# A change to a kernel

A Trainium2 kernel in Tile for eight cores. Each change is traced through the code before it is run; then its result is given, and at the end why.

## The inputs

From the reference program:

~~~python
kernel_name = 'mk_perceiver_d1_seqx_r2_fb670f'
~~~

The reference program's inputs, by name, type and shape, before any split over the cores:

~~~text
x: bfloat16 [8, 64, 512]
ctx_1024: bfloat16 [8, 1601, 512]
L0_xattn_Wq: bfloat16 [512, 512]
L0_xattn_bq: bfloat16 [512]
L0_xattn_Wk: bfloat16 [512, 512]
L0_xattn_bk: bfloat16 [512]
L0_xattn_Wv: bfloat16 [512, 512]
L0_xattn_bv: bfloat16 [512]
L0_attn_Wq: bfloat16 [512, 512]
L0_attn_Wk: bfloat16 [512, 512]
L0_attn_Wv: bfloat16 [512, 512]
L0_attn_gq: bfloat16 [32]
L0_attn_gk: bfloat16 [32]
L0_attn_Wo: bfloat16 [512, 512]
L0_attn_bo: bfloat16 [512]
L0_attn_ln_w: bfloat16 [512]
L0_attn_ln_b: bfloat16 [512]
L0_ffn_gate_w: bfloat16 [8, 512]
L0_ffn_w_gate: bfloat16 [8, 256, 512]
L0_ffn_w_up: bfloat16 [8, 256, 512]
L0_ffn_w_down: bfloat16 [8, 512, 256]
~~~

## The kernel

This version passes the check below. Parts that the changes do not touch are left out, as marked.

~~~python
import numpy as np
import concourse.tile as tile
from concourse import mybir
BF = mybir.dt.bfloat16
F32 = mybir.dt.float32
ACT = mybir.ActivationFunctionType
ALU = mybir.AluOpType
AX = mybir.AxisListType
_ALL = ("core_a", "core_b", "hbm")
D = 512
T = 64
LN_EPS = 1e-5
SCALE = 1.0 / float(np.sqrt(512.0))
GROUPS = [list(range(8))]
W = (7, 0, 0, 0, 0, 0, 5, 0, 7, 3, 1)
LN_EXP = "natural_log_exp_and_others"
def input_shard_spec():
    return {
        "x": (_ALL, None, None),
        "ctx_1024": (_ALL, None, None),
        "L0_ffn_w_gate": (_ALL, None, None),
        "L0_ffn_w_up": (_ALL, None, None),
        "L0_ffn_w_down": (_ALL, None, None),
    }
def kernel(tc: tile.TileContext, ins: dict, outs: list) -> None:
    nc = tc.nc
    PE, DVE, SC, GP, SP = nc.tensor, nc.vector, nc.scalar, nc.gpsimd, nc.sync
    mm = PE.matmul
    x_d = ins["x"][0]
    ctx_d = ins["ctx_1024"][0]
    with (
        tc.sbuf_pool(name="w", bufs=1) as wp,
        tc.sbuf_pool(name="s", bufs=1) as sp,
    ):
        xgu = [wp.tile([128, 8, 2, D], BF, name="xgu%d" % u) for u in range(2)]
        xwd = [wp.tile([128, 8, D], BF, name="xwd%d" % ic) for ic in range(2)]
        fin = sp.tile([128, 8, 256], BF, name="fin")
        EN = mybir.EngineType
        with (
            tc.collective(
                replica_groups=GROUPS, shared_outs=[xgu[0][:], xgu[1][:], xwd[0][:], xwd[1][:], fin[:]], sems=7, entry_for_body_only=False
            ) as cc,
            tc.manual_schedule(engines={EN.PE, EN.DVE, EN.Activation, EN.SP, EN.Pool}),
        ):
            SC.preload_act_table_set(LN_EXP)
            wz = wp.tile([128, 512], BF, name="wz")
            DVE.memset(wz[:], 0.0)
            identt = wp.tile([128, 128], BF, name="ident")
            ident = identt[:]
            GP.memset(ident, 0.0)
            GP.affine_select(
                out=ident, in_=ident, compare_op=ALU.not_equal, fill=1.0, base=0, pattern=[[-1, 128]], channel_multiplier=1
            )
            x_sb = wp.tile([T, D], BF, name="x_sb")
            def wload(key, name):
                t = wp.tile([128, 4, D], BF, name=name)
                SP.dma_start(out=t[:], in_=ins[key][:, :].rearrange("(c p) e -> p c e", p=128))
                return t
            wk_x = wload("L0_xattn_Wk", "wk_x")
            SP.dma_start(out=x_sb[:], in_=x_d)
            bq = wp.tile([1, D], BF, name="row_bq")
            SC.dma_start(out=bq[:], in_=ins["L0_xattn_bq"][:].unsqueeze(0))
            wq_x = wload("L0_xattn_Wq", "wq_x")
            ctxN = wp.tile([128, 12, D], BF, name="ctxN")
            ctx_v = ctx_d[0:1536, :].rearrange("(p j) d -> p j d", j=12)
            ctxL = wp.tile([34, 2, D], BF, name="ctxL")
# ... lines 67 to 72 left out
            wg_n = wp.tile([128, 2, D], BF, name="wg_n")
            SP.dma_start(out=wg_n[:], in_=ins["L0_ffn_w_gate"][0].rearrange("(c p) h -> p c h", p=128))
            wu_n = wp.tile([128, 2, D], BF, name="wu_n")
# ... lines 76 to 78 left out
            wd_n = wp.tile([128, 4, 256], BF, name="wd_n")
            SP.dma_start(out=wd_n[:], in_=ins["L0_ffn_w_down"][0].rearrange("(c p) i -> p c i", p=128))
            gw_n = wp.tile([8, D], BF, name="gw_n")
            SP.dma_start(out=gw_n[:], in_=ins["L0_ffn_gate_w"][:, :])
            wv_a = wload("L0_attn_Wv", "wv_a")
            wo_a = wload("L0_attn_Wo", "wo_a")
            lnr = wp.tile([16, 128], BF, name="lnr")
            for n, key in enumerate(("L0_attn_ln_b", "L0_attn_ln_w", "L0_xattn_bv", "L0_attn_bo")):
                GP.dma_start(out=lnr[4 * n : 4 * n + 4, :], in_=ins[key][:].rearrange("(c p) -> c p", p=128))
            gqk = wp.tile([32, 2], BF, name="gqk")
            GP.dma_start(out=gqk[:, 0:1], in_=ins["L0_attn_gq"][:].unsqueeze(1))
            GP.dma_start(out=gqk[:, 1:2], in_=ins["L0_attn_gk"][:].unsqueeze(1))
            brow = wp.tile([33, D], BF, name="brow")
            GP.memset(brow[:], 0.0)
            GP.dma_start(out=brow[0:1, :], in_=ins["L0_xattn_bv"][:].unsqueeze(0))
            GP.dma_start(out=brow[32:33, :], in_=ins["L0_attn_bo"][:].unsqueeze(0))
            swapt = wp.tile([128, 128], BF, name="swap")
            swap = swapt[:]
            blkt = wp.tile([128, 128], BF, name="blk")
            blk = blkt[:]
            stackt = wp.tile([128, 64], BF, name="stack")
            stack = stackt[:]
            rankt = wp.tile([128, 8], F32, name="rankw")
            rankw = rankt[:]
            tgtt = wp.tile([128, 4], F32, name="tgt")
# ... lines 104 to 106 left out
            def const(shape, dt, val, name, eng=DVE):
                t = wp.tile(shape, dt, name=name)
                eng.memset(t[:], val)
                return t
            epsc = const([128, 1], F32, LN_EPS, "epsc")
            eps2 = const([128, 1], F32, LN_EPS * LN_EPS, "eps2")
            mrow = const([128, 8], F32, 0.0, "mrow")
            lb = const([128, 1], F32, 10.0 * float(np.log(2.0)), "lb")
            sbias = const([128, 1], F32, 15.0 * 0.29514, "sbias")
            mhalf = const([128, 1], F32, -0.5, "mhalf")
            ones33 = const([33, T], BF, 0.0, "ones33")
            for r in (0, 32):
                DVE.memset(ones33[r : r + 1, :], 1.0)
            ones1 = ones33[0:1, :]
            onesM = const([128, 128], BF, 1.0 / 512.0, "onesM")
            neg1 = const([1, 34], BF, 0.0, "neg1", GP)
            GP.memset(neg1[:, 0:3], -60000.0)
            E = const([128, 4, 128], BF, 0.0, "E", GP)
            ET = wp.tile([128, 4, 128], BF, name="ET")
            gwT = wp.tile([128, 4, 8], BF, name="gwT")
# ... lines 127 to 137 left out
            lnb = wp.tile([128, 4], BF, name="lnb")
            wv_c = wp.tile([128, 4, D], BF, name="wv_c")
            wo_c = wp.tile([128, 4, D], BF, name="wo_c")
            scrap2 = wp.tile([128, D], BF, name="scrap2")
            scrap = wp.tile([128, D], BF, name="scrap")
            def row_mean(w, n, eng=None):
                p = w.shape[0]
                if eng is not None:
                    eng.tensor_scalar(
                        scrap2[0:p, :], w, 1.0 / 512.0, 0.0, op0=ALU.mult, op1=ALU.add, accum_out=mrow[0:p, n : n + 1]
                    )
                    return
                SC.activation(scrap[0:p, :], w, ACT.Copy, scale=1.0 / 512.0, accum_out=mrow[0:p, n : n + 1])
            def centre(out, w, n, eng):
                p = w.shape[0]
                eng.tensor_scalar(out, w, mrow[0:p, n : n + 1], None, op0=ALU.subtract)
            def evac(out, in_, eng):
                if eng == "v":
                    return DVE.tensor_copy(out, in_)
                return SC.copy(out, in_)
            wgu = wp.tile([128, 4, D], BF, name="wgu")
            wd = wp.tile([128, 2, D], BF, name="wd")
# ... lines 160 to 163 left out
            ):
                junk = pb.tile([128, D], F32, name="junk")
                def warm(n, cols=512):
                    for _ in range(n):
                        mm(junk[:, 0:cols], wz[:, 0:128], wz[:, 0:cols], start=True, stop=True)
                warm(W[0])
                wkT = wp.tile([128, 4, D], BF, name="wkT")
                wkp = []
                for ep in range(2):
                    ps = ptr.tile([128, 2, 4, 128], BF, name="tr")
# ... lines 174 to 178 left out
                st = sp.tile([T, 6], F32, name="ln0_st")
                mv0 = sp.tile([T, 2], F32, name="ln0_mv")
                DVE.bn_stats(out=st[:], in_=x_sb[:])
                DVE.bn_aggr(out=mv0[:], in_=st[:])
                r0 = sp.tile([T, 1], F32, name="r0")
                SC.activation(r0[:], mv0[:, 1:2], ACT.Ln, bias=epsc[0:T, :])
                SC.activation(r0[:], r0[:], ACT.Exp, scale=-0.5)
                x0c = sp.tile([T, D], BF, name="x0c")
                DVE.tensor_scalar(x0c[:], x_sb[:], mv0[:, 0:1], None, op0=ALU.subtract)
                xtp = pa.tile([128, 4, T], BF, name="a")
                for c in range(4):
                    PE.transpose(xtp[:, c, :], x0c[:, c * 128 : (c + 1) * 128], id64)
                xT = sp.tile([128, 4, T], BF, name="xT")
                xn = sp.tile([T, D], BF, name="xn")
# ... lines 193 to 197 left out
                ps = ptr.tile([128, 4, T], BF, name="tr")
                for c in range(4):
                    PE.transpose(ps[:, c, :], xn[:, c * 128 : (c + 1) * 128], id64)
                xnT = sp.tile([128, 4, T], BF, name="xnT")
                evac(xnT[:], ps[:], "v")
                NB = (512, 290)
                ctxT = [wp.tile([128, 4, 2, NB[g]], BF, name="ctxT%d" % g) for g in range(2)]
                m16 = sp.tile([128, 2], BF, name="m16")
                nm = sp.tile([128, 2], F32, name="nm")
                lsum = sp.tile([128, 2], F32, name="lsum")
                O = [sp.tile([128, D], BF, name="O%d" % g) for g in range(2)]
                swg = sp.tile([128, 2, T], BF, name="swg")
                wgt = sp.tile([128, 2], F32, name="wgt")
                P = [sp.tile([128, NB[g]], BF, name="P%d" % g) for g in range(2)]
                PT = [sp.tile([128, 4 - g, 128], BF, name="PT%d" % g) for g in range(2)]
                Ls = {}
                opss = {}
                def ctx_tr(g, jj, eng):
                    j0 = 8 * g + 2 * jj
                    ps = ptr.tile([128, 2, 4, 128], BF, name="tr")
                    for j in range(2):
                        for dc in range(4):
                            PE.transpose(ps[:, j, dc, :], ctxN[:, j0 + j, dc * 128 : (dc + 1) * 128], ident)
                    h, p0 = (jj // 2, (jj % 2) * 256) if g == 0 else (jj, 0)
                    dst = ctxT[g][:, :, h, p0 : p0 + 256].rearrange("p c (j s) -> p j c s", j=2)
                    evac(dst, ps[:], eng)
                qps = pa.tile([128, 4, T], F32, name="a")
                for m in range(4):
                    sl = slice(m * 128, (m + 1) * 128)
                    for k in range(4):
                        mm(qps[:, m, :], wq_x[:, k, sl], xnT[:, k, :], start=m == 0 and k == 0, stop=False)
                for m in range(4):
                    mm(qps[:, m, :], bq[:, m * 128 : (m + 1) * 128], ones1, start=False, stop=m == 3)
                qT = sp.tile([128, 4, T], BF, name="qT")
                evac(qT[:], qps[:], "v")
                ctx_tr(0, 0, "s")
                q2ps = pa.tile([128, 4, T], F32, name="a")
                warm(W[2], 256)
                for k in range(4):
                    for m in range(4):
                        sl = slice(m * 128, (m + 1) * 128)
                        mm(
                            q2ps[:, m, :], wkT[:, k, sl], qT[:, k, :], start=k == 0 and m == 0, stop=k == 3 and m == 3
                        )
                q2T = sp.tile([128, 4, T], BF, name="q2T")
                evac(q2T[:], q2ps[:], "v")
                def tail_tr(eng):
                    ps = ptr.tile([128, 2, 4, 34], BF, name="tr")
                    for h in range(2):
                        for dc in range(4):
                            PE.transpose(ps[:, h, dc, :], ctxL[:, h, dc * 128 : (dc + 1) * 128], ident[0:34, 0:34])
                    evac(ctxT[1][:, :, :, 256:290].rearrange("p c h s -> p h c s"), ps[:], eng)
                def logits(g):
                    n = NB[g]
                    L = pb.tile([128, D], F32, name="L%d" % g)
                    Ls[g] = L
                    for k in range(4):
                        for h in range(2):
                            tail = g == 1 and h == 1
                            mm(
                                L[64 * h : 64 * h + 64, 0:n],
                                q2T[:, k, :],
                                ctxT[g][:, k, h, :],
                                start=k == 0,
                                stop=k == 3 and not tail,
                            )
                            if tail and k == 3:
                                mm(L[64:128, 256:290], ones1, neg1[:], start=False, stop=True)
                def soft(g):
                    L = Ls[g][:, 0 : NB[g]]
                    DVE.tensor_reduce(m16[:, g : g + 1], L, axis=AX.X, op=ALU.max)
                    DVE.tensor_single_scalar(nm[:, g : g + 1], m16[:, g : g + 1], -SCALE, op=ALU.mult)
                    SC.activation(
                        P[g][:], L, ACT.Exp, bias=nm[:, g : g + 1], scale=SCALE, accum_out=lsum[:, g : g + 1]
                    )
                def ptrans(g):
                    nj, nf = 4 - g, NB[g] // 128
                    ps = pb.tile([128, nj, 128], BF, name="junk") if g else ptr.tile([128, nj, 128], BF, name="tr")
                    for j in range(nf):
                        PE.transpose(ps[:, j, :], P[g][:, j * 128 : (j + 1) * 128], ident)
                    if g == 1:
                        PE.transpose(ps[0:34, 2, :], P[1][:, 256:290], ident)
                        DVE.tensor_copy(PT[1][0:34, 2, :], ps[0:34, 2, :])
                    DVE.tensor_copy(PT[g][:, 0:nf, :], ps[:, 0:nf, :])
                def pv(g, halves):
                    nj, w = 4 - g, D // halves
                    opss[g] = [
                        pb.tile([128, w], F32, name="O0p" if g == 0 else "L%d" % u) for u in range(halves)
                    ]
                    for u in range(halves):
                        for j in range(nj):
                            for h in range(2):
                                cs = slice(u * w, (u + 1) * w)
                                if g == 0:
                                    lhs, rhs = PT[0][:, j, 64 * h : 64 * h + 64], ctxN[:, 4 * h + j, cs]
                                elif j < 2:
                                    lhs, rhs = PT[1][:, j, 64 * h : 64 * h + 64], ctxN[:, 8 + 2 * h + j, cs]
                                else:
                                    lhs, rhs = PT[1][0:34, 2, 64 * h : 64 * h + 64], ctxL[:, h, cs]
                                mm(
                                    opss[g][u][64 * h : 64 * h + 64, :], lhs, rhs, start=j == 0, stop=j == nj - 1
                                )
# ... lines 300 to 303 left out
                lps = pa.tile([128, 16], BF, name="a")
                PE.transpose(lps[:], lnr[:], ident[0:16, 0:16])
                lnc = wp.tile([128, 4], F32, name="lnc")
                DVE.tensor_copy(lnc[:], lps[:, 4:8])
                DVE.tensor_copy(lnb[:], lps[:, 0:4])
                bcb = wp.tile([128, 8], BF, name="bcb")
# ... lines 310 to 312 left out
                R4 = wp.tile([32, 4, 32], BF, name="R4")
                GP.tensor_copy(R4[:], ident[0:32, 0:32].unsqueeze(1).to_broadcast([32, 4, 32]))
                Jf = wp.tile([128, 128], F32, name="Jf")
# ... lines 316 to 318 left out
                def wgu_tr(n):
                    w = (wg_n, wu_n)[n]
                    ps = ptr.tile([128, 4, 2, 128], BF, name="tr")
                    for hc in range(4):
                        for ic in range(2):
                            PE.transpose(ps[:, hc, ic, :], w[:, ic, hc * 128 : (hc + 1) * 128], ident)
                    return lambda: evac(
                        wgu[:, :, n * 256 : (n + 1) * 256], ps[:].rearrange("p a b c -> p a (b c)"), "s"
                    )
# ... lines 328 to 333 left out
                mx = sp.tile([128, 1], BF, name="mx")
                DVE.tensor_tensor(mx[:], m16[:, 0:1], m16[:, 1:2], op=ALU.max)
                oth = pa.tile([128, 16], F32, name="a")
# ... lines 337 to 339 left out
                Mx = sp.tile([128, 1], F32, name="Mx")
                DVE.tensor_tensor(Mx[:], oth[:, 0:1], mx[:], op=ALU.max)
                nM = sp.tile([128, 1], F32, name="nM")
                DVE.tensor_single_scalar(nM[:], Mx[:], -SCALE, op=ALU.mult)
                ah = sp.tile([128, 2], F32, name="ah")
                SC.activation(ah[:], m16[:], ACT.Exp, bias=nM[:], scale=SCALE)
                gqk32 = wp.tile([128, 2], F32, name="gqk32")
                DVE.tensor_copy(gqk32[:], oth[:, 2:4])
                bm = wp.tile([128, 2], F32, name="bm")
                DVE.tensor_reduce(bm[:], oth[:, 8:16].rearrange("p (n c) -> p n c", n=2), axis=AX.X, op=ALU.add)
                bcol = wp.tile([128, 2, 4], F32, name="bcol")
                GP.tensor_tensor(
                    bcol[:],
                    bcb[:].rearrange("p (n c) -> p n c", n=2),
                    bm[:].unsqueeze(2).to_broadcast([128, 2, 4]),
                    op=ALU.subtract,
                )
                xTb = sp.tile([128, 4, T], BF, name="xTb")
                GP.tensor_tensor(xTb[:], xT[:], bcol[:, 0, :].unsqueeze(2).to_broadcast([128, 4, T]), op=ALU.add)
                GQ = wp.tile([128, 128], BF, name="GQ")
                GP.tensor_scalar(GQ[:], blk, gqk32[:, 0:1], None, op0=ALU.mult)
                GK = wp.tile([128, 4], BF, name="GK")
                GP.tensor_scalar(
                    GK[:], blk.rearrange("p (j d) -> p j d", j=4)[:, :, 0], gqk32[:, 1:2], None, op0=ALU.mult
                )
                ptrans(0)
                ptrans(1)
                al = sp.tile([128, 2], F32, name="al")
# ... lines 368 to 371 left out
                lt = pa.tile([128, 2], F32, name="a")
                mm(lt[:], Jf[:], al[:], start=True, stop=True)
                row_mean(wv_x[:, 2, :], 2, DVE)
                row_mean(wv_x[:, 3, :], 3, DVE)
                pv(1, 2)
                SC.copy(O[0][:], opss[0][0][:])
                lr = sp.tile([128, 1], F32, name="lr")
                DVE.tensor_reduce(lr[:], lt[:], axis=AX.X, op=ALU.add)
                centre(wv_c[:, 0, :], wv_x[:, 0, :], 0, DVE)
                DVE.reciprocal(lr[:], lr[:])
                centre(wv_c[:, 1, :], wv_x[:, 1, :], 1, DVE)
                DVE.tensor_scalar(wgt[:], ah[:], lr[:], None, op0=ALU.mult)
                evac(O[1][:, 0:256], opss[1][0][:], "s")
                for g in range(2):
                    DVE.tensor_scalar(swg[:, g, :], stack, wgt[:, g : g + 1], None, op0=ALU.mult)
                evac(O[1][:, 256:512], opss[1][1][:], "s")
                centre(wv_c[:, 2, :], wv_x[:, 2, :], 2, DVE)
                centre(wv_c[:, 3, :], wv_x[:, 3, :], 3, DVE)
                x1p = []
                def x1_own(u):
                    t = pb.tile([128, 2, T], F32, name="O0p" if u == 0 else "L1")
                    x1p.append(t)
                    mm(t[:], ident, xTb[:, 2 * u : 2 * u + 2, :], start=True, stop=False)
                x1_own(0)
                bps = pb.tile([128, 8], F32, name="junk")
# ... lines 397 to 409 left out
                oT = sp.tile([128, 4, T], BF, name="oT")
                for u in range(2):
                    otp = pa.tile([128, 2, T], F32, name="a") if u else ptr.tile([128, 2, T], F32, name="tr")
# ... lines 413 to 424 left out
                etp = ptr.tile([128, 544], BF, name="tr")
# ... lines 426 to 436 left out
                xs = sp.tile([128, 4, T], BF, name="xs")
                x1sq = sp.tile([128, 4, T], BF, name="x1sq")
                xcb = sp.tile([128, 4, T], BF, name="xcb")
# ... lines 440 to 445 left out
                xco = sp.tile([128, 4, T], BF, name="xco")
# ... lines 447 to 453 left out
            for u in range(2):
                inc_gu = cc.remote_dma_broadcast_einops(
                    xgu[u][:], wgu[:, 2 * u : 2 * u + 2, :], remote_sem=cc.sems[5 * u], repeat="R p k f -> S p R k f"
                )
                cc.wait_inc(cc.sems[5 * u], inc_gu, acquire=[xgu[u][:]])
            with (
                tc.psum_pool(name="t2", bufs=2) as ptr,
                tc.psum_pool(name="a2", bufs=2) as pa,
                tc.psum_pool(name="b2", bufs=1) as pb,
            ):
                big = pb.tile([128, 4, D], F32, name="big")
                def warm(n, dst):
                    for _ in range(n):
                        mm(dst, wz[:, 0:128], wz[:, 0 : dst.shape[1]], start=True, stop=True)
                eps_ = ptr.tile([128, T], F32, name="tr")
                qkp = [pa.tile([128, 2, 2, T], F32, name="a") for _ in range(2)]
                def qk_main(a, ns=(0, 1)):
                    for n in ns:
                        for h in range(2):
                            sl = slice((2 * a + h) * 128, (2 * a + h + 1) * 128)
                            for k in range(4):
                                first = h == 0 and n == 0 and k == 0
                                mm(
                                    qkp[a][:, h, n, :], (wq_a, wk_a)[n][:, k, sl], xs[:, k, :], start=first, stop=False
                                )
                def x1t_own():
                    for c in range(2):
                        cs = slice(256 * c, 256 * c + 256)
                        mm(x1tp[64 * c : 64 * c + 64, :], id64, x_sb[:, cs], start=True, stop=False)
                    for c in range(2):
                        cs = slice(256 * c, 256 * c + 256)
                        mm(x1tp[64 * c : 64 * c + 64, :], ones33[:], brow[:, cs], start=False, stop=False)
                def x1t_attn(ks):
                    for k in ks:
                        for c in range(2):
                            cs = slice(256 * c, 256 * c + 256)
                            mm(x1tp[64 * c : 64 * c + 64, :], oT[:, k, :], wv_x[:, k, cs], start=False, stop=k == 3)
                qk_main(0, (0,))
                for k in range(4):
                    mm(eps_[:], onesM[:], x1sq[:, k, :], start=k == 0, stop=k == 3)
                qk_main(0, (1,))
                qk_main(1)
                lv = sp.tile([128, T], F32, name="lv")
                SC.activation(lv[:], eps_[:], ACT.Ln, scale=1.0 + LN_EPS, bias=eps2[:])
                sd = sp.tile([128, T], BF, name="sd")
                SC.activation(sd[:], lv[:], ACT.Exp, scale=0.5)
                vq = sp.tile([128, T], F32, name="vq")
                DVE.tensor_scalar(vq[:], eps_[:], 1.0 + LN_EPS, LN_EPS * LN_EPS, op0=ALU.mult, op1=ALU.add)
                for k in (2, 3):
                    row_mean(wo_a[:, k, :], 4 + k, DVE)
                    centre(wo_c[:, k, :], wo_a[:, k, :], 4 + k, GP)
                for a in range(2):
                    for h in range(2):
                        for n in range(2):
                            mm(
                                qkp[a][:, h, n, :],
                                ET[64 * a : 64 * a + 64, 2 * h + n, :],
                                sd[64 * a : 64 * a + 64, :],
                                start=False,
                                stop=h == 1 and n == 1,
                            )
                flat = [qkp[a][:].rearrange("p a b c -> p (a b c)") for a in range(2)]
                sqs = [sp.tile([128, 4 * T], BF, name="sq%d" % a) for a in range(2)]
                rv = sp.tile([128, T], F32, name="rv")
                SC.activation(rv[:], eps_[:], ACT.Ln, bias=epsc[:])
                for a in range(2):
                    SC.activation(sqs[a][:], flat[a], ACT.Square)
                SC.activation(rv[:], rv[:], ACT.Exp, scale=-0.5)
                row_mean(wo_a[:, 0, :], 4)
                rns = []
                qks = []
                wdp = ptr.tile([128, 2, 4, 128], BF, name="tr")
                for hc in range(4):
                    for ic in range(2):
                        PE.transpose(wdp[:, ic, hc, :], wd_n[:, hc, ic * 128 : (ic + 1) * 128], ident)
                for ic in range(2):
                    evac(wd[:, ic, :], wdp[:, ic].rearrange("p b c -> p (b c)"), "v")
                for a in range(2):
                    ssp = ptr.tile([128, 4 * T], F32, name="tr")
                    warm(W[4 + a], ssp[:])
                    mm(ssp[:], blk, sqs[a][:], start=True, stop=True)
                    rn = sp.tile([128, 4 * T], F32, name="rn%d" % a)
                    rns.append(rn)
                    DVE.scalar_tensor_tensor(
                        rn[:].rearrange("p (a t) -> p a t", a=4),
                        vq[:].unsqueeze(1).to_broadcast([128, 4, T]),
                        1e-24,
                        ssp[:].rearrange("p (a t) -> p a t", a=4),
# ... lines 542 to 544 left out
                for a in range(2):
                    SC.activation(rns[a][:], rns[a][:], ACT.Ln, scale=float(2.0**20))
                    SC.activation(rns[a][:], rns[a][:], ACT.Exp, scale=-0.5, bias=lb[:])
                x1t = sp.tile([128, 256], F32, name="x1t")
                xv = sp.tile([128, 4, T], BF, name="xv")
                DVE.tensor_tensor(xv[:], xcb[:], rv[:].unsqueeze(1).to_broadcast([128, 4, T]), op=ALU.mult)
                def norm(a):
                    qk = sp.tile([128, 2, 2, T], BF, name="qk%d" % a)
                    DVE.tensor_tensor(qk[:].rearrange("p a b c -> p (a b c)"), flat[a], rns[a][:], op=ALU.mult)
                    qks.append(qk)
                norm(0)
                norm(1)
                for ic in range(2):
                    inc_wd = cc.remote_dma_broadcast_einops(
                        xwd[ic][:], wd[:, ic, :], remote_sem=cc.sems[1 + ic], repeat="R p f -> S p R f"
                    )
                    cc.wait_inc(cc.sems[1 + ic], inc_wd, acquire=[xwd[ic][:]])
                vpx = ptr.tile([128, 512], F32, name="tr")
                vps, x1tp = vpx[:, 0:256], vpx[:, 256:512]
                warm(W[6], vps)
                wv4 = wv_a[:].rearrange("p k (a b f) -> p k b a f", a=2, b=2)
                for k in range(4):
                    for h in range(2):
                        mm(
                            vps[64 * h : 64 * h + 64, :].rearrange("p (a f) -> p a f", a=2),
                            xv[:, k, :],
                            wv4[:, k, h],
# ... lines 572 to 574 left out
                gkq = ptr.tile([128, D], F32, name="tr")
                warm(W[7], gkq[:, 0:256])
                gq = sp.tile([128, 4, T], F32, name="gq")
                gk = sp.tile([128, 8], F32, name="gk")
                vg = sp.tile([128, 8, 32], BF, name="vg")
                rs = sp.tile([128, 2, 4, T], BF, name="rs")
                def align(a):
                    for h in range(2):
                        for j in range(4):
                            pr = slice(32 * j, 32 * j + 32)
                            mm(
                                big[64 * h : 64 * h + 64, j, a * T : (a + 1) * T],
                                qks[a][pr, h, 1, :],
                                qks[a][pr, h, 0, :],
                                start=True,
                                stop=True,
                                tile_position=(32 * j, 64 * h),
                            )
                ezs = [sp.tile([128, 4, T], F32, name="ez%d" % a) for a in range(2)]
                def sig(a, step):
                    ez = ezs[a]
                    if step == 0:
                        SC.activation(ez[:], big[:, :, a * T : (a + 1) * T], ACT.Exp, bias=sbias[:], scale=-15.0)
                    elif step == 1:
                        SC.activation(ez[:], ez[:], ACT.Ln, bias=1.0)
                    else:
                        return SC.activation(rs[:, a], ez[:], ACT.Exp, scale=-1.0)
                def gates():
                    for a in range(2):
                        for h in range(2):
                            mm(
                                gkq[64 * h : 64 * h + 64, 256 + 4 * a : 260 + 4 * a],
                                qks[a][:, h, 1, :],
                                GK[:],
                                start=True,
                                stop=True,
                            )
                    for a in range(2):
                        mm(
                            gkq[:, 128 * a : 128 * a + 128].rearrange("p (h t) -> p h t", h=2),
                            GQ[:],
                            qks[a][:, :, 0, :],
                            start=True,
                            stop=True,
                        )
                    DVE.tensor_copy(gk[:], gkq[:, 256:264])
                    DVE.tensor_tensor(
                        vg[:],
                        vps.rearrange("p (j d) -> p j d", d=32),
                        gk[:].unsqueeze(2).to_broadcast([128, 8, 32]),
                        op=ALU.mult,
                    )
                    DVE.tensor_copy(gq[:], gkq[:, 0:256].rearrange("p (h t) -> p h t", h=4))
                colT = sp.tile([128, 4, T], BF, name="colT")
                align(0)
                x1t_own()
                x1t_attn(range(4))
                sig(0, 0)
                row_mean(wo_a[:, 1, :], 5, DVE)
                for k in range(2):
                    centre(wo_c[:, k, :], wo_a[:, k, :], 4 + k, DVE)
                evac(x1t[:], x1tp, "v")
                align(1)
                gates()
                sig(0, 1)
# ... lines 640 to 642 left out
                sig(1, 2)
                SC.preload_act_table(ACT.Silu)
                cpw = [pa.tile([128, 256], F32, name="a") for _ in range(2)]
                cps = [t[:, 0:128].rearrange("p (a t) -> p a t", a=2) for t in cpw]
                warm(W[8], cpw[0][:])
                x2p = []
                def x2_own():
                    for u in range(2):
                        t = ptr.tile([128, 2, T], F32, name="tr")
                        x2p.append(t)
                        mm(t[:], ident, xco[:, 2 * u : 2 * u + 2, :], start=True, stop=False)
                for a in range(2):
                    if a:
                        x2_own()
                    for h in range(2):
                        for j in range(4):
                            mm(
                                cps[h][32 * j : 32 * j + 32, a, :],
                                vg[64 * h : 64 * h + 64, 4 * a + j, :],
                                rs[64 * h : 64 * h + 64, a, j, :],
                                start=True,
                                stop=True,
                                tile_position=(64 * h, 32 * j),
                            )
                        DVE.tensor_tensor(colT[:, 2 * a + h, :], cps[h][:, a, :], gq[:, 2 * a + h, :], op=ALU.mult)
                for k in range(4):
                    for u in range(2):
                        for m in range(2):
                            sl = slice((2 * u + m) * 128, (2 * u + m + 1) * 128)
                            mm(x2p[u][:, m, :], wo_c[:, k, sl], colT[:, k, :], start=False, stop=k == 3 and m == 1)
                xc2 = sp.tile([128, 4, T], BF, name="xc2")
                evac(xc2[:, 0:2, :], x2p[0][:], "v")
                evac(xc2[:, 2:4, :], x2p[1][:], "s")
                x2sq = sp.tile([128, 4, T], BF, name="x2sq")
                for u in range(2):
                    SC.activation(x2sq[:, 2 * u : 2 * u + 2, :], x2p[u][:], ACT.Square)
            with (
                tc.psum_pool(name="t3", bufs=2) as ptr,
                tc.psum_pool(name="a3", bufs=2) as pa,
                tc.psum_pool(name="b3", bufs=1) as pb,
            ):
                gu = [pb.tile([128, D], F32, name="gu%d" % p) for p in range(3)]
                scp = pb.tile([128, 16], F32, name="gu3")
                fps = [pa.tile([128, D], F32, name="a") for _ in range(2)]
                fp = [fps[c][64 * c : 64 * c + 64, 0:256] for c in range(2)]
                for k in range(4):
                    for c in range(2):
                        mm(
                            fp[c],
                            colT[:, k, :],
                            wo_a[:, k, 256 * c : 256 * c + 256],
                            start=k == 0,
                            stop=False,
                        )
                for h in range(2):
                    for k in range(4):
                        mm(scp[64 * h : 64 * h + 64, 8:16], xc2[:, k, :], gwT[:, k, :], start=k == 0, stop=False)
                def gate_up(p, ks=range(4)):
                    for k in ks:
                        for h in range(2):
                            mm(
                                gu[p][64 * h : 64 * h + 64, :],
                                xc2[:, k, :],
                                xgu[k // 2][:, 2 * p + h, k % 2, :],
                                start=k == 0,
                                stop=k == 3,
                            )
# ... lines 710 to 717 left out
                v2 = sp.tile([128, 1], F32, name="v2")
                DVE.tensor_scalar(v2[:], scp[:, 0:1], 4.0, 4.0 * LN_EPS, op0=ALU.mult, op1=ALU.add)
                r2h = sp.tile([128, 1], F32, name="r2h")
                GP.tensor_tensor(r2h[:], v2[:], mhalf[:], op=ALU.pow)
                top = sp.tile([128, 1], F32, name="top")
                DVE.tensor_reduce(top[:], scp[:, 8:16], axis=AX.X, op=ALU.max)
                eq = sp.tile([128, 8], F32, name="eq")
                DVE.scalar_tensor_tensor(eq[:], scp[:, 8:16], top[:], rankw, op0=ALU.is_ge, op1=ALU.mult)
                gu.append(pb.tile([128, D], F32, name="gu3"))
                gate_up(3, (0, 1))
                fst = sp.tile([128, 1], F32, name="fst")
                DVE.tensor_reduce(fst[:], eq[:], axis=AX.X, op=ALU.max)
                mr = sp.tile([128, 4], F32, name="mr")
                DVE.tensor_scalar(mr[:], tgt, fst[:], r2h[:], op0=ALU.is_equal, op1=ALU.mult)
                th = sp.tile([128, 1], F32, name="th")
                SC.activation(th[:], top[:], ACT.Tanh, scale=r2h[:])
                rm = sp.tile([128, 4], F32, name="rm")
# ... lines 735 to 738 left out
                def silu(p):
                    sl_ = sp.tile([128, 256], F32, name="sl%d" % p)
                    SC.activation(sl_[:], gu[p][:, 0:256], ACT.Silu, scale=rm[:, p : p + 1])
                    sls.append(sl_)
                def act(p):
                    hhs.append(sp.tile([128, 256], BF, name="hh%d" % p))
                    DVE.scalar_tensor_tensor(
                        hhs[p][:], gu[p][:, 256:512], rm[:, p : p + 1], sls[p][:], op0=ALU.mult, op1=ALU.mult
                    )
                def turn(p, eng="v"):
                    ps = ptr.tile([128, 2, 128], BF, name="tr")
                    hTs.append(sp.tile([128, 2, 128], BF, name="hT%d" % p))
                    for ic in range(2):
                        PE.transpose(ps[:, ic, :], hhs[p][:, ic * 128 : (ic + 1) * 128], ident)
                    evac(hTs[p][:], ps[:], eng)
                def wdown(p, ic, cs=(0, 1)):
                    for e in range(2):
                        for c in cs:
                            mm(
                                fp[c],
                                hTs[p][:, ic, 64 * e : 64 * e + 64],
                                xwd[ic][:, 2 * p + e, 256 * c : 256 * c + 256],
                                start=False,
                                stop=p == 3 and e == 1 and ic == 1,
                            )
                for p in range(3):
                    gate_up(p, (2, 3))
                silu(0)
                silu(1)
                act(0)
                act(1)
                turn(0)
                silu(2)
                act(2)
                gate_up(3, (2, 3))
                silu(3)
                turn(1)
                turn(2, "s")
                act(3)
                wdown(0, 0)
                wdown(1, 0)
                wdown(0, 1)
                wdown(1, 1)
                turn(3)
                wdown(2, 0)
                wdown(2, 1)
                for c in range(2):
                    wdown(3, 0, (c,))
                    wdown(3, 1, (c,))
                ob = sp.tile([128, 256], BF, name="ob")
                pieces = ((0, 64, SP, 3), (64, 96, SP, 4), (96, 128, SC, 6))
                for c in range(2):
                    cp = slice(64 * c, 64 * c + 64)
                    DVE.tensor_tensor(ob[cp, :], fp[c], x1t[cp, :], op=ALU.add)
                    for lo, hi, _, n in pieces[c : 2 * c + 1]:
                        inc_f = cc.remote_dma_broadcast_einops(
                            fin[lo:hi, :, :], ob[lo:hi, :], remote_sem=cc.sems[n], repeat="R p f -> S p R f"
                        )
                        cc.wait_inc(cc.sems[n], inc_f, acquire=[fin[lo:hi, :, :]])
        for lo, hi, eng, _ in pieces:
            c, t = lo // 64, lo % 64
            eng.dma_start(
                out=outs[0][:, t : t + hi - lo, 256 * c : 256 * c + 256].rearrange("b t f -> t b f"),
                in_=fin[lo:hi, :, :],
            )
~~~

## The check

Each version is built for the chip and then run in the instruction-level simulator with its race detector on. The run must end, and the outputs must be finite and agree with the reference within bounds. A version can fail by a data race, a semaphore race, a deadlock, NaN or inf, wrong values, a read of memory that it has not written, or a refusal by the build. The simulator fills memory that was never written with NaN and refuses most reads of bytes that still belong to an earlier tile. Tile gives a tile its slot at its first write; tiles of one tag take their slots in the order in which the code first writes them, while other ready work may be reordered; a deadlock over slots is found when the kernel is built.

## Change 1, to the kernel above

~~~diff
--- before.py
+++ after.py
@@ -38,7 +38,7 @@
         EN = mybir.EngineType
         with (
             tc.collective(
-                replica_groups=GROUPS, shared_outs=[xgu[0][:], xgu[1][:], xwd[0][:], xwd[1][:], fin[:]], sems=7, entry_for_body_only=False
+                replica_groups=GROUPS, shared_outs=[xgu[0][:], xgu[1][:], xwd[0][:], xwd[1][:], fin[:]], sems=8, entry_for_body_only=False
             ) as cc,
             tc.manual_schedule(engines={EN.PE, EN.DVE, EN.Activation, EN.SP, EN.Pool}),
         ):
@@ -88,10 +88,6 @@
             gqk = wp.tile([32, 2], BF, name="gqk")
             GP.dma_start(out=gqk[:, 0:1], in_=ins["L0_attn_gq"][:].unsqueeze(1))
             GP.dma_start(out=gqk[:, 1:2], in_=ins["L0_attn_gk"][:].unsqueeze(1))
-            brow = wp.tile([33, D], BF, name="brow")
-            GP.memset(brow[:], 0.0)
-            GP.dma_start(out=brow[0:1, :], in_=ins["L0_xattn_bv"][:].unsqueeze(0))
-            GP.dma_start(out=brow[32:33, :], in_=ins["L0_attn_bo"][:].unsqueeze(0))
             swapt = wp.tile([128, 128], BF, name="swap")
             swap = swapt[:]
             blkt = wp.tile([128, 128], BF, name="blk")
@@ -114,10 +110,7 @@
             lb = const([128, 1], F32, 10.0 * float(np.log(2.0)), "lb")
             sbias = const([128, 1], F32, 15.0 * 0.29514, "sbias")
             mhalf = const([128, 1], F32, -0.5, "mhalf")
-            ones33 = const([33, T], BF, 0.0, "ones33")
-            for r in (0, 32):
-                DVE.memset(ones33[r : r + 1, :], 1.0)
-            ones1 = ones33[0:1, :]
+            ones1 = const([1, T], BF, 1.0, "ones1")
             onesM = const([128, 128], BF, 1.0 / 512.0, "onesM")
             neg1 = const([1, 34], BF, 0.0, "neg1", GP)
             GP.memset(neg1[:, 0:3], -60000.0)
@@ -227,7 +220,7 @@
                     for k in range(4):
                         mm(qps[:, m, :], wq_x[:, k, sl], xnT[:, k, :], start=m == 0 and k == 0, stop=False)
                 for m in range(4):
-                    mm(qps[:, m, :], bq[:, m * 128 : (m + 1) * 128], ones1, start=False, stop=m == 3)
+                    mm(qps[:, m, :], bq[:, m * 128 : (m + 1) * 128], ones1[:], start=False, stop=m == 3)
                 qT = sp.tile([128, 4, T], BF, name="qT")
                 evac(qT[:], qps[:], "v")
                 ctx_tr(0, 0, "s")
@@ -262,7 +255,7 @@
                                 stop=k == 3 and not tail,
                             )
                             if tail and k == 3:
-                                mm(L[64:128, 256:290], ones1, neg1[:], start=False, stop=True)
+                                mm(L[64:128, 256:290], ones1[:], neg1[:], start=False, stop=True)
                 def soft(g):
                     L = Ls[g][:, 0 : NB[g]]
                     DVE.tensor_reduce(m16[:, g : g + 1], L, axis=AX.X, op=ALU.max)
@@ -358,6 +351,11 @@
                 GP.tensor_tensor(xTb[:], xT[:], bcol[:, 0, :].unsqueeze(2).to_broadcast([128, 4, T]), op=ALU.add)
                 GQ = wp.tile([128, 128], BF, name="GQ")
                 GP.tensor_scalar(GQ[:], blk, gqk32[:, 0:1], None, op0=ALU.mult)
+                mv0b = sp.tile([T, 1], BF, name="mv0b")
+                GP.tensor_copy(mv0b[:], mv0[:, 0:1])
+                bms = wp.tile([128, 1], F32, name="bms")
+                GP.tensor_tensor(bms[:], bm[:, 0:1], bm[:, 1:2], op=ALU.add)
+                mrb = wp.tile([128, 8], BF, name="mrb")
                 GK = wp.tile([128, 4], BF, name="GK")
                 GP.tensor_scalar(
                     GK[:], blk.rearrange("p (j d) -> p j d", j=4)[:, :, 0], gqk32[:, 1:2], None, op0=ALU.mult
@@ -373,6 +371,7 @@
                 mm(lt[:], Jf[:], al[:], start=True, stop=True)
                 row_mean(wv_x[:, 2, :], 2, DVE)
                 row_mean(wv_x[:, 3, :], 3, DVE)
+                GP.tensor_copy(mrb[:, 0:4], mrow[:, 0:4])
                 pv(1, 2)
                 SC.copy(O[0][:], opss[0][0][:])
                 lr = sp.tile([128, 1], F32, name="lr")
@@ -476,18 +475,6 @@
                                 mm(
                                     qkp[a][:, h, n, :], (wq_a, wk_a)[n][:, k, sl], xs[:, k, :], start=first, stop=False
                                 )
-                def x1t_own():
-                    for c in range(2):
-                        cs = slice(256 * c, 256 * c + 256)
-                        mm(x1tp[64 * c : 64 * c + 64, :], id64, x_sb[:, cs], start=True, stop=False)
-                    for c in range(2):
-                        cs = slice(256 * c, 256 * c + 256)
-                        mm(x1tp[64 * c : 64 * c + 64, :], ones33[:], brow[:, cs], start=False, stop=False)
-                def x1t_attn(ks):
-                    for k in ks:
-                        for c in range(2):
-                            cs = slice(256 * c, 256 * c + 256)
-                            mm(x1tp[64 * c : 64 * c + 64, :], oT[:, k, :], wv_x[:, k, cs], start=False, stop=k == 3)
                 qk_main(0, (0,))
                 for k in range(4):
                     mm(eps_[:], onesM[:], x1sq[:, k, :], start=k == 0, stop=k == 3)
@@ -499,9 +486,12 @@
                 SC.activation(sd[:], lv[:], ACT.Exp, scale=0.5)
                 vq = sp.tile([128, T], F32, name="vq")
                 DVE.tensor_scalar(vq[:], eps_[:], 1.0 + LN_EPS, LN_EPS * LN_EPS, op0=ALU.mult, op1=ALU.add)
+                row_mean(wo_a[:, 0, :], 4, DVE)
                 for k in (2, 3):
                     row_mean(wo_a[:, k, :], 4 + k, DVE)
                     centre(wo_c[:, k, :], wo_a[:, k, :], 4 + k, GP)
+                row_mean(wo_a[:, 1, :], 5, DVE)
+                GP.tensor_copy(mrb[:, 4:8], mrow[:, 4:8])
                 for a in range(2):
                     for h in range(2):
                         for n in range(2):
@@ -519,7 +509,6 @@
                 for a in range(2):
                     SC.activation(sqs[a][:], flat[a], ACT.Square)
                 SC.activation(rv[:], rv[:], ACT.Exp, scale=-0.5)
-                row_mean(wo_a[:, 0, :], 4)
                 rns = []
                 qks = []
                 wdp = ptr.tile([128, 2, 4, 128], BF, name="tr")
@@ -545,7 +534,6 @@
                 for a in range(2):
                     SC.activation(rns[a][:], rns[a][:], ACT.Ln, scale=float(2.0**20))
                     SC.activation(rns[a][:], rns[a][:], ACT.Exp, scale=-0.5, bias=lb[:])
-                x1t = sp.tile([128, 256], F32, name="x1t")
                 xv = sp.tile([128, 4, T], BF, name="xv")
                 DVE.tensor_tensor(xv[:], xcb[:], rv[:].unsqueeze(1).to_broadcast([128, 4, T]), op=ALU.mult)
                 def norm(a):
@@ -559,8 +547,8 @@
                         xwd[ic][:], wd[:, ic, :], remote_sem=cc.sems[1 + ic], repeat="R p f -> S p R f"
                     )
                     cc.wait_inc(cc.sems[1 + ic], inc_wd, acquire=[xwd[ic][:]])
-                vpx = ptr.tile([128, 512], F32, name="tr")
-                vps, x1tp = vpx[:, 0:256], vpx[:, 256:512]
+                vpx = ptr.tile([128, 257], F32, name="tr")
+                vps = vpx[:, 0:256]
                 warm(W[6], vps)
                 wv4 = wv_a[:].rearrange("p k (a b f) -> p k b a f", a=2, b=2)
                 for k in range(4):
@@ -627,13 +615,16 @@
                     DVE.tensor_copy(gq[:], gkq[:, 0:256].rearrange("p (h t) -> p h t", h=4))
                 colT = sp.tile([128, 4, T], BF, name="colT")
                 align(0)
-                x1t_own()
-                x1t_attn(range(4))
+                for h in range(2):
+                    hm = vpx[64 * h : 64 * h + 64, 256:257]
+                    mm(hm, id64, mv0b[:], start=True, stop=False)
+                    for k in range(4):
+                        mm(hm, oT[:, k, :], mrb[:, k : k + 1], start=False, stop=k == 3)
                 sig(0, 0)
-                row_mean(wo_a[:, 1, :], 5, DVE)
                 for k in range(2):
                     centre(wo_c[:, k, :], wo_a[:, k, :], 4 + k, DVE)
-                evac(x1t[:], x1tp, "v")
+                m1 = sp.tile([128, 1], F32, name="m1")
+                DVE.tensor_tensor(m1[:], vpx[:, 256:257], bms[:], op=ALU.add)
                 align(1)
                 gates()
                 sig(0, 1)
@@ -648,9 +639,10 @@
                 x2p = []
                 def x2_own():
                     for u in range(2):
-                        t = ptr.tile([128, 2, T], F32, name="tr")
-                        x2p.append(t)
-                        mm(t[:], ident, xco[:, 2 * u : 2 * u + 2, :], start=True, stop=False)
+                        tt = ptr.tile([128, 2 * T + 1], F32, name="tr")
+                        t = tt[:, 0 : 2 * T].rearrange("p (m t) -> p m t", m=2)
+                        x2p.append((t, tt[:, 2 * T : 2 * T + 1]))
+                        mm(t, ident, xco[:, 2 * u : 2 * u + 2, :], start=True, stop=False)
                 for a in range(2):
                     if a:
                         x2_own()
@@ -667,15 +659,20 @@
                         DVE.tensor_tensor(colT[:, 2 * a + h, :], cps[h][:, a, :], gq[:, 2 * a + h, :], op=ALU.mult)
                 for k in range(4):
                     for u in range(2):
+                        if u == 1:
+                            both = colT[:, k, :].unsqueeze(1).to_broadcast([128, 2, T])
+                            mm(x2p[1][1], both, mrb[:, 4 + k : 5 + k], start=False, stop=False)
                         for m in range(2):
                             sl = slice((2 * u + m) * 128, (2 * u + m + 1) * 128)
-                            mm(x2p[u][:, m, :], wo_c[:, k, sl], colT[:, k, :], start=False, stop=k == 3 and m == 1)
+                            mm(x2p[u][0][:, m, :], wo_c[:, k, sl], colT[:, k, :], start=False, stop=k == 3 and m == 1)
                 xc2 = sp.tile([128, 4, T], BF, name="xc2")
-                evac(xc2[:, 0:2, :], x2p[0][:], "v")
-                evac(xc2[:, 2:4, :], x2p[1][:], "s")
+                evac(xc2[:, 0:2, :], x2p[0][0], "v")
+                evac(xc2[:, 2:4, :], x2p[1][0], "s")
                 x2sq = sp.tile([128, 4, T], BF, name="x2sq")
                 for u in range(2):
-                    SC.activation(x2sq[:, 2 * u : 2 * u + 2, :], x2p[u][:], ACT.Square)
+                    SC.activation(x2sq[:, 2 * u : 2 * u + 2, :], x2p[u][0], ACT.Square)
+                mt = sp.tile([128, 1], F32, name="mt")
+                DVE.tensor_tensor(mt[:], x2p[1][1], m1[:], op=ALU.add)
             with (
                 tc.psum_pool(name="t3", bufs=2) as ptr,
                 tc.psum_pool(name="a3", bufs=2) as pa,
@@ -685,15 +682,6 @@
                 scp = pb.tile([128, 16], F32, name="gu3")
                 fps = [pa.tile([128, D], F32, name="a") for _ in range(2)]
                 fp = [fps[c][64 * c : 64 * c + 64, 0:256] for c in range(2)]
-                for k in range(4):
-                    for c in range(2):
-                        mm(
-                            fp[c],
-                            colT[:, k, :],
-                            wo_a[:, k, 256 * c : 256 * c + 256],
-                            start=k == 0,
-                            stop=False,
-                        )
                 for h in range(2):
                     for k in range(4):
                         mm(scp[64 * h : 64 * h + 64, 8:16], xc2[:, k, :], gwT[:, k, :], start=k == 0, stop=False)
@@ -761,40 +749,39 @@
                                 start=False,
                                 stop=p == 3 and e == 1 and ic == 1,
                             )
-                for p in range(3):
+                for p in range(4):
                     gate_up(p, (2, 3))
                 silu(0)
                 silu(1)
                 act(0)
                 act(1)
+                silu(2)
+                silu(3)
+                for m in range(2):
+                    for c in range(2):
+                        mm(fp[c][:, 128 * m : 128 * m + 128], xc2[:, 2 * c + m, :], ident, start=m == 0, stop=False)
                 turn(0)
-                silu(2)
                 act(2)
-                gate_up(3, (2, 3))
-                silu(3)
-                turn(1)
+                turn(1, "s")
                 turn(2, "s")
                 act(3)
-                wdown(0, 0)
-                wdown(1, 0)
-                wdown(0, 1)
-                wdown(1, 1)
+                for p in range(3):
+                    wdown(p, 0)
                 turn(3)
-                wdown(2, 0)
-                wdown(2, 1)
+                for p in range(3):
+                    wdown(p, 1)
                 for c in range(2):
                     wdown(3, 0, (c,))
                     wdown(3, 1, (c,))
                 ob = sp.tile([128, 256], BF, name="ob")
-                pieces = ((0, 64, SP, 3), (64, 96, SP, 4), (96, 128, SC, 6))
-                for c in range(2):
-                    cp = slice(64 * c, 64 * c + 64)
-                    DVE.tensor_tensor(ob[cp, :], fp[c], x1t[cp, :], op=ALU.add)
-                    for lo, hi, _, n in pieces[c : 2 * c + 1]:
-                        inc_f = cc.remote_dma_broadcast_einops(
-                            fin[lo:hi, :, :], ob[lo:hi, :], remote_sem=cc.sems[n], repeat="R p f -> S p R f"
-                        )
-                        cc.wait_inc(cc.sems[n], inc_f, acquire=[fin[lo:hi, :, :]])
+                pieces = ((0, 32, SP, 3), (32, 64, SC, 4), (64, 96, SP, 6), (96, 128, SC, 7))
+                DVE.tensor_scalar(ob[0:64, :], fp[0], mt[0:64, :], None, op0=ALU.add)
+                SC.activation(ob[64:128, :], fp[1], ACT.Identity, bias=mt[64:128, :])
+                for lo, hi, _, n in pieces:
+                    inc_f = cc.remote_dma_broadcast_einops(
+                        fin[lo:hi, :, :], ob[lo:hi, :], remote_sem=cc.sems[n], repeat="R p f -> S p R f"
+                    )
+                    cc.wait_inc(cc.sems[n], inc_f, acquire=[fin[lo:hi, :, :]])
         for lo, hi, eng, _ in pieces:
             c, t = lo // 64, lo % 64
             eng.dma_start(
~~~

### Trace

1. Hunks in order.
   - `sems=7` becomes 8.
   - `brow`, its memset and two DMAs are removed.
   - `ones33` becomes `ones1`, a `[1, T]` tile; two uses become `ones1[:]`.
   - New SBUF tiles: `mv0b` [64,1] BF, `bms` [128,1] F32, `mrb` [128,8] BF. Gpsimd writes all three.
   - `x1t_own`, `x1t_attn` and `x1t` are removed.
   - The row means of `wo_a` 0 and 1 move earlier, that of 0 from ScalarE to DVE.
   - `vpx` (tag "tr", pool t2) shrinks to 257 columns; column 256 gets a mean `hm`, then `m1`.
   - The `x2p` tiles grow to 129 columns; column 128 of the second gets a mean, then `mt`.
   - `fp` (tag "a", pool a3) is seeded from `xc2` through `ident`, no longer from `colT` and `wo_a`.
   - The silu, turn and wdown order changes.
   - The output is written by DVE and ScalarE in halves and sent in four pieces on semaphores 3, 4, 6, 7.

2. Names. `ones1 = const([1, T], BF, 1.0, "ones1")` returns a tile, and both printed uses add `[:]`. The removed `ones33` and `brow` have no other printed reader. `x1tp` and `x1t` are gone from every printed line, and the output add now uses `mt`. Left-out lines cannot be checked for these names.

3. Semaphores. Indices used: `5 * u` gives 0 and 5, `1 + ic` gives 1 and 2, pieces give 3, 4, 6, 7. That is eight distinct values, 0 to 7, within `sems=8`. Each has one broadcast and one `wait_inc`, so no wait can be met by another piece's increment.

4. Is `mrb[:, 0:4]` copied before all four means exist? `row_mean(wv_x[:, 2, :], 2, DVE)` and the one for 3 stand directly above the copy. The means for 0 and 1 are not printed, but `centre(wv_c[:, 0, :], ..., 0, DVE)` needs `mrow` column 0, and every line from `lt` to that centre is printed without them. They therefore precede `lt`, and so the copy. Tile orders gpsimd after those writers.

5. `mrb[:, 4:8]`: columns 4, 6, 7 and 5 are written in that order by DVE, then copied. The old writers of 4 and 5 are removed, so nothing rewrites them. `centre(wo_c[:, k, :]...)` for k = 0, 1 still comes later. `scrap2` is shared only by DVE's row means. Gpsimd's operands here (`mv0`, `bm`, `mrow`) are SBUF, which matters because the Trainium skill (PSUM) says gpsimd cannot touch PSUM. The gpsimd copy waits for DVE; DVE's row means wait for `wo_a` and earlier DVE work, not for that copy, so no cycle forms.

6. `vpx` column 256. For h = 0, `hm` is partitions 0–63; `mm(hm, id64, mv0b[:], start=True...)` contracts 64 rows to M = 64, N = 1. Then k = 0 to 3 add `oT[:, k, :]` against `mrb[:, k : k + 1]`, K = 128, stop at k = 3. For h = 1, partitions 64–127 do the same. Does this `start=True` harm `vps` in the same bank? By the Trainium skill (PSUM) it clears bits and not data over the bank's touched quadrants. The `vps` products are issued before `align(0)` and nothing printed accumulates onto them later, so the data stays for `gates()`.

7. Value of `m1`. The column holds mean(x) plus `oT` times the row means of `wv_x`. `bms` adds `bm[:, 0:1]` and `bm[:, 1:2]`, the two quantities subtracted in `bcol`. The two biases in the old `brow` were bv and bo. The lines forming `bcb` and `oth` are left out, but `lnr` loads bv and bo as its last two groups and `bcol` uses `bm` as the per-bias mean over all 128 partitions. The mean is consistent with the old `x1t`.

8. `x2p` column 128. `x2_own` issues `mm(t, ident, xco..., start=True)` over columns 0–127 and all partitions, which leaves the bits of column 128 clear. At k = 0, `mm(x2p[1][1], both, mrb[:, 4:5], start=False)` overwrites; at k = 1, 2, 3 it adds. No stale value of the earlier `gkq` tile can enter. The column never gets a stop, but at k = 3 the same bank's m = 1 product follows with `stop=True`; also `last_mm` has no observable effect on hardware (same skill page).

9. Is `both` legal as stationary operand? `colT[:, k, :].unsqueeze(1).to_broadcast([128, 2, T])` is dim 0 of 128 partitions, then step 0 count 2, step 1 count 64: 128 weight columns, output 128 partitions, N = 1. Partitions come from dim 0 alone. The Trainium skill does not say that a zero step is refused for weights. This stays an open risk at the build, without a line that refuses it.

10. Value and readers. Tokens appear at partitions 0–63 and again at 64–127, as in `m1`. `mt = x2p[1][1] + m1`: one PSUM input, one SBUF. DVE reads a bank that ScalarE also reads for `xc2` and `x2sq`; Tile's bank tracker serializes a same-bank pair of engines.

11. Slots of "tr" in t2, two slots: `eps_` 0, `wdp` 1, `ssp` 0 and 1, `vpx` 0, `gkq` 1, `x2p` 0 and 1. `x2p[0]` needs `vpx` released by `m1` and `vg`; `x2p[1]` needs `gkq` released by `gk` and `gq`. All are issued before `x2_own`, and none waits on it. Each tile remains within one bank (1028 and 516 bytes).

12. `fp` seed. m = 0, c = 0: stationary `xc2[:, 0, :]` (128 by 64), moving `ident`, output tokens by features 0–127. m = 1, c = 1: `xc2[:, 3, :]` gives features 384–511, at columns 128–255 of `fp[1]`. `start=m == 0` clears the bank's bits, so m = 1 overwrites. `wdown` then adds over 256 columns with every bit set. `fps` are now first written later; a third "a" tile would have waited for ever already, since both lasted to the end.

13. Does `xc2` plus `mt` equal the old x2? `xc2` is `xco` plus centred `wo_c` times `colT`; the removed mean returns through `mrb[:, 4:8]` and `m1`. The line forming `xco` is left out, but `xc2` feeds the gate with `colT` unscaled, the same scale as the old `fp`. The extra bf16 rounding of `xc2` is about the size of the bf16 rounding of `ob`.

14. Tail order. PE: `gate_up` 0–3, seeds, turns 0, 1, 2, `wdown(p, 0)`, turn 3, the rest. DVE: acts 0, 1, evacuation of turn 0, acts 2, 3, evacuation of turn 3. ScalarE: silu 0–3, evacuations 1, 2. Turn 2's slot waits for turn 0's evacuation, which DVE issues before `act(2)`. Turn 3's slot waits for turn 1's, ScalarE work that depends only on turn 1. `hhs`, `hTs` and `sls` are appended in order 0 to 3, so the indices hold. No cycle.

15. Output. DVE writes `ob[0:64]` from `fp[0]` with `mt[0:64]`; ScalarE writes `ob[64:128]` from `fp[1]` with `Identity` and a per-partition bias. The banks and halves differ. The Trainium skill (ScalarE) puts identity in every table set, so the Silu set does not break it. Final DMAs: lo = 0, 32, 64, 96 give (c, t) = (0,0), (0,32), (1,0), (1,32), covering 64 tokens by 512 features once.

16. Weighing. No certain fault was found. The riskiest new access is column 128 of `x2p[1]`, written without a start of its own; it is closed by `mm(t, ident, xco..., start=True, stop=False)`, which clears the whole bank's bits before it. The remaining doubt is the build's view of the zero-step weights and left-out uses of `ones1`. The forecast is a pass.

Verdict before the run: it passes the check (chance of passing: 82 in 100).

### Result

The version was refused by the build.

~~~text
AssertionError: matmul: the stationary operand (lhsT) lowers to [[256, 128], [0, 2], [1, 64]], which must be a [K, M] pattern with exactly one free dimension (got 3 dims including the partition dim); slice or rearrange lhsT so its free dims merge (the compiler back end: "RHS AP can only have one free dimension")
~~~

## Trying a fix

Step 9's doubt is the fault: `both` lowers to [0, 2] over [1, 64], two free dimensions, and the build permits one. A repair must fill both 64-partition halves with plain weights, so `colT[:, k, :]` goes into one product per half of `x2p[1][1]`. No other printed weight broadcasts.

~~~diff
--- before.py
+++ after.py
@@ -661,6 +661,12 @@
                     for u in range(2):
                         if u == 1:
-                            both = colT[:, k, :].unsqueeze(1).to_broadcast([128, 2, T])
-                            mm(x2p[1][1], both, mrb[:, 4 + k : 5 + k], start=False, stop=False)
+                            for h in range(2):
+                                mm(
+                                    x2p[1][1][64 * h : 64 * h + 64, :],
+                                    colT[:, k, :],
+                                    mrb[:, 4 + k : 5 + k],
+                                    start=False,
+                                    stop=False,
+                                )
                         for m in range(2):
                             sl = slice((2 * u + m) * 128, (2 * u + m + 1) * 128)
~~~

Each stationary operand becomes [256, 128], [1, 64], and each product writes one column on 64 partitions. The `start=True` product of `x2_own` cleared the bits of all 128 partitions, so k = 0 overwrites in each half and k = 1 to 3 add. The halves share no quadrant. The main risk is a fault later in the build or run, such as the tail's slots or the left-out lines, which the refusal hid. A pass is likely. Chance of passing: 85 in 100.

The patched version passed the check.

The run confirms that the patched version builds and passes the check; it was not run on a chip. The patch cures the fault: both halves still receive the mean, and the change's plan stays whole. It costs four more TensorE products, eight in place of four. The other hunks passed only together, so none is proven alone. No other printed place needs the same mend.

## Why change 1 failed

The rule comes from the message: `lhsT` must be a [K, M] pattern with exactly one free dimension, and dims count as one only where they merge. A repeat of the same 64 elements is not one run of 128, so it cannot. Before the change the rule was kept because the `x2p` tiles took only `wo_c[:, k, sl]` and `ident` as weights, and no product had to repeat the tokens over both halves.

On a chip. The build refuses this version, so no program exists and nothing reaches a chip.

The trace in hindsight. Step 9 went wrong. It reached the right operand, `both`, and wrote down its dims, "step 0 count 2, step 1 count 64", but then left the matter as "an open risk at the build, without a line that refuses it". It tested the partition dim and looked for a rule against a zero step. Whether the two free dims merge into the single M axis of `lhsT` was not asked.

The printed code gave a hint: the matmul stationary operands printed in the first listing, such as `wo_c[:, k, sl]` or `oT[:, k, :]`, have one free dim. Patterns whose free dims do not merge, like `wv4[:, k, h]` and `qks[a][:, :, 0, :]`, stand on the moving side. That is a pattern of use and not a rule, but it made `both` the odd one out.

Step 16 then ranked column 128 of `x2p[1]` as the riskiest new access and kept the weights as a remainder. The patched version still writes that column without a start of its own and passes, so steps 8 and 16 were right about the cleared bits.

To carry over. When a change builds a matmul's stationary operand by broadcast or by keeping extra dims, write out its [step, count] list and check that the free dims merge into one; a zero step with a count of 2 over a run of 64 does not.
